# A change to a kernel

A Trainium2 kernel in raw Bass. Each change is traced through the code before it is run; then its result is given, and at the end why.

## The inputs

From the reference program:

~~~python
kernel_name = 'mk_audio_tower_d2_tok_audfeat512_r4_4d01a3'
~~~

The reference program's inputs, by name, type and shape:

~~~text
x: float32 [16, 750, 128]
L0_tok_kernel: float32 [3, 128, 384]
L0_attn_q_w: float32 [128, 128]
L0_attn_kv_w: float32 [256, 128]
L0_ffn_Wg: float32 [128, 8]
L0_ffn_W1: float32 [8, 128, 256]
L0_ffn_b1: float32 [8, 256]
L0_ffn_W2: float32 [8, 256, 128]
L0_ffn_b2: float32 [8, 128]
L1_attn_W_in: float32 [128, 512]
L1_attn_b_in: float32 [512]
L1_attn_Wq: float32 [64, 32]
L1_attn_Wk: float32 [64, 32]
L1_attn_Wv: float32 [64, 64]
L1_attn_W_out: float32 [512, 128]
L1_attn_b_out: float32 [128]
L1_ffn_gate_w: float32 [8, 128]
L1_ffn_gate_b: float32 [8]
L1_ffn_sw1: float32 [2, 512, 128]
L1_ffn_sb1: float32 [2, 512]
L1_ffn_sw2: float32 [2, 128, 512]
L1_ffn_sb2: float32 [2, 128]
L1_ffn_rw1: float32 [8, 512, 128]
L1_ffn_rb1: float32 [8, 512]
L1_ffn_rw2: float32 [8, 128, 512]
L1_ffn_rb2: float32 [8, 128]
~~~

## The kernel

This version passes the check below. Parts that the changes do not touch are left out, as marked.

~~~python
from contextlib import ExitStack
import concourse.bass as bass
from concourse import mybir
F32 = mybir.dt.float32
F32R = mybir.dt.float32r
ALU = mybir.AluOpType
ACT = mybir.ActivationFunctionType
AX = mybir.AxisListType
P = 128
B = 16
T_IN = 750
WINDOW = 3
T = T_IN - WINDOW + 1
HALF = T // 2
TILES = -(-T // P)
ROWS = [min(P, T - P * c) for c in range(TILES)]
LAST = ROWS[-1]
HALVES = [slice(0, HALF), slice(HALF, T)]
# ... lines 19 to 28 left out
def at_least(k, low):
    return not isinstance(k, int) or k >= low
def before(k, high):
    return not isinstance(k, int) or k < high
# ... lines 33 to 42 left out
    def sem(name):
        made.append(nc.alloc_semaphore(f"{name}{tag}"))
        return made[-1]
# ... lines 46 to 58 left out
def normalize(pool, g, rows, b, centred, n):
    tiles = bass.ds(b * TILES, TILES)
# ... lines 61 to 65 left out
def take_statistics(dve, g, b, tiles):
    for c in tiles:
        at = bass.ds(b * TILES + c, 1)
        dve.bn_stats(g.stats[:, at, :].rearrange("p o s -> p (o s)"), g.h[:, at, :].rearrange("p o d -> p (o d)"))
def weights_and_statistics(nc, g, jobs, tag, taken):
# ... lines 71 to 78 left out
    with ExitStack() as ctx:
        sem = semaphores(nc, ctx, "_" + tag)
        def sb(name, shape):
            return ctx.enter_context(nc.sbuf_tensor(f"{name}_{tag}", shape, F32))
# ... lines 83 to 156 left out
def turn_tiles(pe, g, turn, rows):
    for c, n in enumerate(ROWS):
        last = pe.transpose(turn[:, c // 4, (c % 4) * P:(c % 4) * P + n], rows[0:n, c, :], g.ident[0:n, 0:n])
# ... lines 160 to 179 left out
def quasi_recurrent(nc, g, x, w):
    GATES = 3
    with ExitStack() as ctx:
        def sb(name, shape, dt=F32):
            return ctx.enter_context(nc.sbuf_tensor(name, shape, dt))
        sem = semaphores(nc, ctx)
# ... lines 186 to 206 left out
        with nc.Block() as block:
            @block.sync
            def _(sp):
                sp.dma_start(w_raw[:, :, :], w.rearrange("k d n -> d k n")).then_inc(w_loaded, 16)
                def load(b, slot):
                    if at_least(b, 2):
                        sp.wait_ge(x_turned, b - 1)
                    sp.dma_start(x_rows[:, slot, 0:full_in, :],
                                 x[bass.ds(b, 1), 0:full_in * P, :].rearrange("o (c p) d -> (o p) c d", p=P)
                                 ).then_inc(x_loaded[slot], 16)
                    sp.dma_start(x_rows[0:rows_in[-1], slot, full_in, :],
                                 x[bass.ds(b, 1), full_in * P:T_IN, :].rearrange("o p d -> (o p) d")
# ... lines 219 to 221 left out
            def _(pe):
                def turn(b, slot):
                    half = b // 2 if isinstance(b, int) else None
                    pe.wait_ge(x_loaded[slot], 32 * (half + 1) if half is not None else (b - slot) * 16 + 32)
# ... lines 226 to 231 left out
                def convolve(b, slot):
                    pe.wait_ge(x_split, b + 1)
                    for gate in range(GATES):
# ... lines 235 to 237 left out
                        for h, cols in enumerate(HALVES):
                            for k in range(WINDOW):
                                for j, (a, m) in enumerate([(w_hi, x_hi), (w_hi, x_lo), (w_lo, x_hi)]):
                                    last = pe.matmul(out[:, h, 0:HALF], a[:, k, gate * P:(gate + 1) * P],
# ... lines 242 to 244 left out
                def turn_back(b, slot):
# ... lines 246 to 248 left out
                    for c, n in enumerate(ROWS):
# ... lines 250 to 263 left out
            def _(act):
# ... lines 265 to 272 left out
                def open_gates(b, slot):
                    for gate, func in enumerate([ACT.Tanh, ACT.Sigmoid, ACT.Sigmoid]):
# ... lines 275 to 277 left out
                        act.activation(gates[:, slot, gate, :].rearrange("p (h n) -> p h n", h=2),
                                       conv[gate % 2][:, :, 0:HALF], func).then_inc(gate_done, 1)
                def keep(b, slot):
                    act.wait_ge(h_turned, b + 1)
                    act.copy(g.h[:, bass.ds(b * TILES, 4), :], turn_out[:, 0, :].rearrange("p (c d) -> p c d", c=4))
                    act.copy(g.h[:, bass.ds(b * TILES + 4, 1), :], turn_out[:, 1:2, 0:P])
                    act.copy(g.h[0:LAST, bass.ds(b * TILES + 5, 1), :], turn_out[0:LAST, 1:2, P:2 * P]
# ... lines 285 to 332 left out
HEADS = 8
DH = P // HEADS
GROUPS = 2
GH = HEADS // GROUPS
UNITS = B * GROUPS
VCOLS = DH + 1
LANE = 32
def attention_inputs(nc, g, w, q_parts, k_parts, v_rows):
    SCALE = float(P) ** -0.5
    with ExitStack() as ctx:
        def sb(name, shape, dt=F32):
            return ctx.enter_context(nc.sbuf_tensor(name, shape, dt))
        sem = semaphores(nc, ctx)
# ... lines 346 to 351 left out
        rows = sb("y_rows", [P, 2, TILES, P])
# ... lines 353 to 356 left out
        v_out = sb("v_out", [P, 2, GROUPS, TILES, GH, VCOLS])
# ... lines 358 to 366 left out
        with nc.Block() as block:
# ... lines 368 to 376 left out
            def _(pe):
                def turn_rows(b, slot):
# ... lines 379 to 381 left out
                    for c, n in enumerate(ROWS):
# ... lines 383 to 385 left out
                def project(b, slot):
                    pe.wait_ge(split, b + 1)
                    for j in range(2):
                        if at_least(b, 1):
                            pe.wait_ge(lo_done[j], b)
                        for h, cols in enumerate(HALVES):
                            for k, (a, m) in enumerate([(w_hi, y_hi), (w_hi, y_lo), (w_lo, y_hi)]):
                                last = pe.matmul(proj[j][:, h, 0:HALF], a[:, j, :], m[:, slot, cols],
# ... lines 394 to 397 left out
                    for c, n in enumerate(ROWS):
# ... lines 399 to 409 left out
            def _(act):
# ... lines 411 to 416 left out
                def keep(b, slot):
                    if at_least(b, 2):
                        act.wait_ge(stored[slot], (b - slot) * (8 * STORES))
                    for j in range(2):
                        act.wait_ge(done[j], b + 1)
                        act.mul(out_hi[j][:, slot, :].rearrange("p (h n) -> p h n", h=2), proj[j][:, :, 0:HALF],
# ... lines 423 to 426 left out
                    for c, n in enumerate(ROWS):
                        last = act.copy(v_out[0:n, slot, :, c, :, 0:DH],
                                        v_proj[0:n, c // 4, (c % 4) * P:(c % 4 + 1) * P]
                                        .rearrange("p (a k d) -> p a k d", a=GROUPS, k=GH))
# ... lines 431 to 438 left out
            def _(dve):
# ... lines 440 to 445 left out
                def low(b, slot):
                    for j in range(2):
                        dve.wait_ge(hi_done[j], b + 1)
                        dve.scalar_tensor_tensor(
                            out=out_lo[j][:, slot, :].rearrange("p (h n) -> p h n", h=2), in0=proj[j][:, :, 0:HALF],
# ... lines 451 to 454 left out
                    if before(b, B - 1):
                        split_y(b + 1, 1 - slot)
                    low(b, slot)
                split_y(0, 0)
                steps(dve, B, 2, step)
            @block.sync
            def _(sp):
                def save(b, slot):
                    asker = (b + B // 2) % B
                    for j, (dram, batch) in enumerate([(q_parts, b), (k_parts, asker)]):
                        sp.wait_ge(lo_done[j], b + 1)
                        for part, src in enumerate([out_hi[j], out_lo[j]]):
                            sp.dma_start(dram[part, bass.ds(batch * P, P), :], src[:, slot, :].bitcast(F32)
                                         ).then_inc(stored[slot], 16)
                    sp.wait_ge(v_kept, b + 1)
                    sp.dma_start(v_rows[bass.ds(asker * GROUPS, GROUPS), :, :].rearrange("g p n -> p g n"),
                                 v_out[:, slot, :, :, :, :].rearrange("p g c k d -> p g (c k d)")
                                 ).then_inc(stored[slot], 16)
                steps(sp, B, 2, save)
                for slot in range(2):
                    sp.wait_ge(stored[slot], 16 * STORES * (B // 2))
def cross_attention(nc, g, w):
    with ExitStack() as ctx:
        q_parts = nc.dram_tensor("q_parts", (2, UNITS * GH * DH, T), F32, kind="Internal").ap()
        k_parts = nc.dram_tensor("k_parts", (2, UNITS * GH * DH, T), F32, kind="Internal").ap()
        v_rows = nc.dram_tensor("v_rows", (UNITS, P, TILES * GH * VCOLS), F32, kind="Internal").ap()
        attention_inputs(nc, g, w, q_parts, k_parts, v_rows)
        def sb(name, shape, dt=F32):
            return ctx.enter_context(nc.sbuf_tensor(name, shape, dt))
# ... lines 484 to 504 stand in the diff
        ring = [ctx.enter_context(nc.psum_tensor(f"to_dve{k}", [P, 512], F32)) for k in range(RING)]
# ... lines 506 to 520 stand in the diff
                    return []
                return [("probe", ahead, i) for i in range(k * SHARE, (k + 1) * SHARE)]
            out = []
            for s in range(STEPS):
                items = probes(1, s + 1) if s < STEPS - 1 else probes(2, 0)
                if s in (2, 3) and at_least(u, 1):
                    items.append(("out", -1, s - 2))
                if s == STEPS - 1 and before(u, UNITS - 1):
                    items.insert(min(len(items), 2), ("max", 1, 0))
                out.append(items)
            return out
        opening = [("probe", 0, i) for i in range(MAXES)] + [("max", 0, 0)] + [("probe", 1, i) for i in range(SHARE)]
        closing = [("out", 0, part) for part in range(2)]
        PER_UNIT = MAXES + 3
        firsts = [len(opening)]
        for u in range(UNITS):
            firsts.append(firsts[-1] + sum(len(items) for items in plan(u)))
        assert PER_UNIT % RING == 0 and all(firsts[u] == firsts[1] + (u - 1) * PER_UNIT for u in range(1, UNITS - 1))
        def number(u, s, k):
            at = sum(len(items) for items in plan(u)[:s]) + k
            if isinstance(u, int):
                return firsts[u] + at, (firsts[u] + at) % RING
            at += firsts[1] - PER_UNIT
            return u * PER_UNIT + at, at % RING
        with nc.Block() as block:
# ... lines 546 to 557 stand in the diff
                    for c0, n, rows in [(0, 4, P)] if part == 0 else [(4, 1, P), (5, 1, LAST)]:
                        h = g.h[0:rows, bass.ds((u // GROUPS) * TILES + c0, n), :].rearrange(
                            "p c (d k) -> p c k d", k=HEADS)[:, :, bass.ds((u % GROUPS) * GH, GH), :]
                        last = pool.tensor_tensor(h, h, o_rows[0:rows, c0:c0 + n, :, :], ALU.add)
                    last.then_inc(added, 1)
                with pool.Fori(0, UNITS) as u:
                    add(u, 0)
                    add(u, 1)
            @block.sync
            def _(sp):
# ... lines 568 to 578 stand in the diff
                    sp.dma_start(v_sb[slot][:, :, :, :].rearrange("p c k d -> p (c k d)"),
# ... lines 580 to 600 stand in the diff
            def _(pe):
                def await_qk(u, slot):
                    if isinstance(u, int):
                        pe.wait_ge(qk_loaded[slot], 16 * QK_LOADS * (u // SLOTS + 1))
                    else:
                        pe.wait_ge(qk_loaded[slot], (u // SLOTS) * (16 * QK_LOADS) + 16 * QK_LOADS)
                def hand_over(u, slot, item, at, bank):
                    kind, ahead, i = item
# ... lines 609 to 616 stand in the diff
                        pe.wait_ge(o_copied, unit * 2 + 2)
# ... lines 618 to 627 stand in the diff
                        first, n = PARTS[i]
                        for c in range(first, first + n):
# ... lines 630 to 644 stand in the diff
                    c = 2 * pair + m
# ... lines 646 to 663 stand in the diff
                        def some(share):
                            for item, at, bank in todo[:share]:
                                hand_over(u, slot, item, at, bank)
                            del todo[:share]
                        def sums(m):
                            if s:
# ... lines 670 to 685 stand in the diff
                for k, item in enumerate(opening):
                    hand_over(0, 0, item, k, k % RING)
                steps3(pe, UNITS, 2, 3, step)
                for m in range(2):
                    sum_one(UNITS - 1, (UNITS - 1) % SLOTS, STEPS - 1, m)
                for k, item in enumerate(closing):
                    hand_over(UNITS - 1, 0, item, firsts[UNITS] + k, (firsts[UNITS] + k) % RING)
            @block.vector
            def _(dve):
                def take(u, item, at, bank):
                    kind, ahead, i = item
# ... lines 697 to 714 stand in the diff
                    else:
                        for j, (c0, n, rows) in enumerate([(0, 4, P)] if i == 0 else [(4, 1, P), (5, 1, LAST)]):
                            first = PARTS[i][0]
                            o = ring[bank][0:rows, (c0 - first) * P:(c0 - first + n) * P].rearrange(
                                "p (c k e) -> p c k e", k=GH, e=LANE)
                            dve.reciprocal(inv[0:rows, c0:c0 + n, :], o[:, :, :, DH]).then_inc(inverted, 1)
                            dve.wait_ge(inverted, unit * 3 + (i + j + 1))
                            if at_least(unit, 1) and j == 0:
                                dve.wait_ge(added, unit * 2 + (i - 1))
                            dve.tensor_tensor(o_rows[0:rows, c0:c0 + n, :, :], o[:, :, :, 0:DH],
                                              inv[0:rows, c0:c0 + n, :].unsqueeze(3).broadcast_to([rows, n, GH, DH]),
                                              ALU.mult).then_inc(scaled, 1)
                        dve.wait_ge(scaled, unit * 3 + (1, 3)[i])
                        dve.sem_inc(used, 1)
                def step(u, slot):
# ... lines 730 to 738 stand in the diff
                    take(0, item, k, k % RING)
                steps3(dve, UNITS, 2, 3, step)
                for k, item in enumerate(closing):
                    take(UNITS - 1, item, firsts[UNITS] + k, (firsts[UNITS] + k) % RING)
            @block.scalar
            def _(act):
                def copy_o(u, half):
                    act.wait_ge(pv_done, u * STEPS + (half + 1) * (STEPS // 2))
                    if half == 0 and at_least(u, 1):
                        act.wait_ge(filled, number(u, 3, len(plan(u)[3]) - 1)[0] + 1)
# ... lines 749 to 764 stand in the diff
E_N = 8
AT = P - E_N
WIDE = AT + P
def router_logits(nc, g, wg_hi, wg_lo, bias, logits, tag, keep=None):
    with ExitStack() as ctx:
        def sb(name, shape, dt=F32):
            return ctx.enter_context(nc.sbuf_tensor(f"{name}_{tag}", shape, dt))
        def ps(name, shape):
            return ctx.enter_context(nc.psum_tensor(f"{name}_{tag}", shape, F32))
        sem = semaphores(nc, ctx, "_" + tag)
        rows = sb("r_rows", [P, 2, TILES, P]) if keep is None else None
        def rows_of(b):
            return rows[:, b % 2, :, :] if keep is None else keep[:, b * TILES:(b + 1) * TILES, 0:P]
        y_hi = sb("r_hi", [P, 2, T], F32R)
        y_lo = sb("r_lo", [P, 2, T], F32R)
        kept = sb("r_kept", [P, T])
        turn = [ps(f"r_turn{k}", [P, 2, 512]) for k in range(2)]
        sums = ps("r_sums", [P, 2, 512])
        back = ps("r_back", [P, 2, 4, P])
        OWN = 4
        centred, pool_ready = sem("r_centred"), sem("r_pool_ready")
        cleared, ready, turned, rounded, split, done, sums_kept, sums_turned = (
            sem("r_" + s) for s in ("cleared", "ready", "turned", "rounded", "split", "done", "sums_kept",
                                    "sums_turned"))
        with nc.Block() as block:
            @block.gpsimd
            def _(pool):
                for part in (wg_hi, wg_lo):
                    for around in (part[:, 0, 0:AT], part[:, 0, AT + E_N:WIDE]):
                        pool.memset(around.bitcast(F32), 0.0).then_inc(cleared, 1)
                pool.memset(logits[:, :, :, :], 0.0).then_inc(cleared, 1)
                for b in range(B):
                    if b >= 2 and keep is None:
                        pool.wait_ge(turned, b - 1)
                    tiles = slice(b * TILES + OWN, (b + 1) * TILES)
# ... lines 800 to 806 left out
            def _(pe):
# ... lines 808 to 815 left out
                for b in range(B):
# ... lines 817 to 819 left out
                    cut = slice(AT - E_N * b, AT - E_N * b + P)
                    for h, cols in enumerate(HALVES):
                        for i, (a, m) in enumerate([(wg_hi, y_hi), (wg_hi, y_lo), (wg_lo, y_hi)]):
                            last = pe.matmul(sums[:, h, 0:HALF], a[:, 0, cut], m[:, b % 2, cols],
# ... lines 824 to 826 left out
                for c, n in enumerate(ROWS):
# ... lines 828 to 837 left out
            def _(dve):
                def norm(b):
                    if b >= 2 and keep is None:
                        dve.wait_ge(turned, b - 1)
                    for c in range(OWN):
                        at = b * TILES + c
                        last = dve.tensor_scalar(rows_of(b)[:, c, :], g.h[:, at, :], g.mean[:, at:at + 1],
                                                 g.rstd[:, at:at + 1], ALU.subtract, ALU.mult)
# ... lines 846 to 854 left out
                dve.tensor_copy(kept[:, :].rearrange("p (h n) -> p h n", h=2), sums[:, :, 0:HALF]).then_inc(sums_kept, 1)
# ... lines 856 to 865 left out
def route(nc, g, logits, gates, k_tokens, k_experts, tag):
    N = B * TILES
    with ExitStack() as ctx:
        def sb(name, shape, dt=F32):
            return ctx.enter_context(nc.sbuf_tensor(f"{name}_{tag}", shape, dt))
        peak = sb("peak", [P, N])
        probs = logits
# ... lines 873 to 880 left out
        sem = semaphores(nc, ctx, "_" + tag)
# ... lines 882 to 886 left out
        with nc.Block() as block:
# ... lines 888 to 943 left out
            def _(act):
                act.wait_ge(chain, 2)
                act.activation(flat, flat, ACT.Exp).then_inc(exped, 1)
            @block.tensor
            def _(pe):
                pe.wait_ge(copied, 1)
                src = gate[:, :, :] if k_experts else probs[:, :, :, :].rearrange("p c b e -> p c (b e)")
                turn_tiles(pe, g, turn, src).then_inc(turned, 1)
def gated_ffn(nc, g, w1_hi, w1_lo, b1, w2_hi, w2_lo, b2, shared_b2, blocks, shared, gates, out, tag):
# ... lines 953 to 960 left out
    PARTS = [slice(0, 3 * P), slice(3 * P, T)]
# ... lines 962 to 971 left out
    with ExitStack() as ctx:
        def sb(name, shape, dt=F32):
            return ctx.enter_context(nc.sbuf_tensor(f"{name}_{tag}", shape, dt))
        def ps(name, shape):
            return ctx.enter_context(nc.psum_tensor(f"{name}_{tag}", shape, F32))
        sem = semaphores(nc, ctx, "_" + tag)
        rows = sb("f_rows", [P, TILES, P])
# ... lines 979 to 995 left out
        def sum_of(slot, item, h):
            place = (slot + item) % 2 if ITEMS % 2 else item % 2
            return down[place][h][:, 0:HALF]
        with nc.Block() as block:
            @block.sync
            def _(sp):
                def fetch(b, slot):
                    for e in range(E_N):
# ... lines 1004 to 1011 left out
                        sp.dma_start(gate[:, e % G_RING, :],
                                     gates[bass.ds(b * E_N + e, 1), :].broadcast_to([P, T])
                                     ).then_inc(gate_in[e % G_RING], 16)
                def store(b):
                    sp.wait_ge(returned, b * 2 + 2)
                    sp.dma_start(out[bass.ds(b, 1), 0:(TILES - 1) * P, :].rearrange("o (c p) d -> (o p) c d", p=P),
                                 g.h[:, bass.ds(b * TILES, TILES - 1), :]).then_inc(stored, 16)
                    sp.dma_start(out[bass.ds(b, 1), (TILES - 1) * P:T, :].rearrange("o p d -> (o p) d"),
                                 g.h[0:LAST, bass.ds(b * TILES + (TILES - 1), 1), :].rearrange("p o d -> p (o d)")
# ... lines 1021 to 1047 left out
            def _(pe):
                def turn_rows(b, slot, part):
# ... lines 1050 to 1053 left out
                    for c in range(3 * part, 3 * part + 3):
                        last = pe.transpose(turn[:, (c % 3) * P:(c % 3) * P + ROWS[c]], rows[0:ROWS[c], c, :],
                                            g.ident[0:ROWS[c], 0:ROWS[c]])
                    last.then_inc(turned, 1)
                def widen(b, slot, k):
                    for h, cols in enumerate(HALVES):
                        if at_least(b, 1) or k:
                            pe.wait_ge(gelu_done, b * (2 * UP) + (2 * k - 1 + h))
                        for i, (a, m) in enumerate([(w1_hi, y_hi), (w1_hi, y_lo), (w1_lo, y_hi)]):
                            last = pe.matmul(up[h][:, 0:HALF], a[:, k, :], m[:, slot, cols],
                                             start=(i == 0), stop=(i == 2))
                        last.then_inc(up_done, 1)
                def narrow(b, slot, k):
                    item = item_of(k)
                    pe.wait_ge(lo_done, b * UP + (k + 1))
                    for h, cols in enumerate(HALVES):
# ... lines 1070 to 1075 left out
                def turn_back(b, slot, part):
# ... lines 1077 to 1080 left out
                    for c in range(3 * part, 3 * part + 3):
                        last = pe.transpose(back[0:ROWS[c], c % 3, :], acc[:, slot, c * P:c * P + ROWS[c]],
# ... lines 1083 to 1104 left out
            def _(act):
# ... lines 1106 to 1111 left out
                def step(b, slot):
                    for k in range(UP):
                        if at_least(b, 1) or k >= 2:
                            act.wait_ge(lo_done, b * UP + (k - 1))
                        for h, cols in enumerate(HALVES):
                            act.wait_ge(up_done, b * (2 * UP) + (2 * k + 1 + h))
                            act.activation(hid[:, k % 2, cols], up[h][:, 0:HALF], ACT.Gelu,
# ... lines 1119 to 1129 left out
            def _(dve):
# ... lines 1131 to 1139 left out
                def take(b, slot, item):
# ... lines 1141 to 1146 left out
                    for h, cols in enumerate(HALVES):
# ... lines 1148 to 1157 left out
                def give_back(b, part):
                    dve.wait_ge(turned_back, b * 2 + (part + 1))
                    for c0, c1, n in [(0, 3, P)] if part == 0 else [(3, 5, P), (5, 6, LAST)]:
                        h = g.h[0:n, bass.ds(b * TILES + c0, c1 - c0), :]
# ... lines 1162 to 1185 left out
    clears = [c for _, _, c in loads if c is not None]
    with ExitStack() as ctx:
        sem = semaphores(nc, ctx, "_" + tag)
# ... lines 1189 to 1201 left out
def expert_choice(nc, g, w):
# ... lines 1203 to 1205 left out
    with ExitStack() as ctx:
        def sb(name, shape, dt=F32):
            return ctx.enter_context(nc.sbuf_tensor(name, shape, dt))
# ... lines 1209 to 1215 left out
        with ExitStack() as inner:
            wg_hi = inner.enter_context(nc.sbuf_tensor("c_wg_hi", [P, 1, WIDE], F32R))
            wg_lo = inner.enter_context(nc.sbuf_tensor("c_wg_lo", [P, 1, WIDE], F32R))
            logits = inner.enter_context(nc.sbuf_tensor("c_logits", [P, TILES, B, E_N], F32))
# ... lines 1220 to 1238 left out
S_HEADS = 8
S_DIM = 64
SLICES = 32
HS = S_HEADS * SLICES
def slice_weights(nc, g, w, wqk_hi, wqk_lo, fold, bias_q, bias_k, bias_out):
    with ExitStack() as ctx:
        def sb(name, shape, dt=F32):
            return ctx.enter_context(nc.sbuf_tensor(name, shape, dt))
        def psum(name, shape):
            return ctx.enter_context(nc.psum_tensor(name, shape, F32))
        sem = semaphores(nc, ctx)
# ... lines 1250 to 1273 left out
        with nc.Block() as block:
            @block.tensor
            def _(pe):
# ... lines 1277 to 1281 left out
                for h in range(S_HEADS):
                    at = slice((h % 4) * SLICES, (h % 4 + 1) * SLICES)
# ... lines 1284 to 1286 left out
                    pe.matmul(p_bo[at, h // 4, :], b_wide[:, h, 0:SLICES], wvo[:, h, :], start=True, stop=True)
                    last = pe.matmul(p_bk[at, h // 4:h // 4 + 1], wqk[:, 1, :], b_col[:, 0, h:h + 1],
# ... lines 1289 to 1315 left out
def slice_attention(nc, g, w, slots):
    with ExitStack() as ctx:
        def sb(name, shape, dt=F32):
            return ctx.enter_context(nc.sbuf_tensor(name, shape, dt))
        sem = semaphores(nc, ctx)
# ... lines 1321 to 1327 left out
        rows = sb("d_rows", [P, 2, TILES, P])
# ... lines 1329 to 1352 left out
        PLACE = {"y": (A, 0), "k0": (A, 1), "out": (A, 2),
# ... lines 1354 to 1356 left out
        LEFT = {"kt0": 0, "qt0": 1, "kt1": 0, "qt1": 1, "out": 0}
        ROUND = {A: 3, B_: 3, C: 3, D: 1}
        START = {A: 2, B_: 1, C: 1, D: 1}
        def place(job, b):
            pair, at = PLACE[job]
            if job in AHEAD:
                if isinstance(b, int) and b == 0:
                    return pair, AHEAD[job]
                return pair, b * ROUND[pair] + (START[pair] - ROUND[pair] + at)
            if isinstance(b, int) and b == B - 1:
                at = LEFT[job]
            return pair, b * ROUND[pair] + (START[pair] + at)
        def free(eng, job, b):
            pair, before_it = place(job, b)
            if not (isinstance(before_it, int) and before_it == 0):
                eng.wait_ge(used[pair], before_it)
        def over(eng, job, b):
            pair, before_it = place(job, b)
            eng.wait_ge(used[pair], before_it + 1)
        K_PARTS, Q_PARTS = [(0, 4), (4, 2)], [(4, 2), (0, 4)]
        Q_BANKS = [PD[:, :].unsqueeze(1), PC[:, :, :]]
        with nc.Block() as block:
            @block.gpsimd
            def _(pool):
# ... lines 1381 to 1387 left out
                def scale_q(b, slot):
                    for part, (c, n) in enumerate(Q_PARTS):
                        pool.wait_ge(q_inverted, b * 2 + (part + 1))
                        at = slice(c * S_HEADS, (c + n) * S_HEADS)
                        q = q_sb[:, slot, at, :]
                        pool.tensor_tensor(q, q, q_sum[:, slot, at].unsqueeze(2).broadcast_to(
# ... lines 1394 to 1415 left out
            def _(pe):
# ... lines 1417 to 1420 left out
                def k_proj(b, slot, j):
# ... lines 1422 to 1424 left out
                    for h, cols in enumerate(HALVES):
                        for i, (a, m) in enumerate([(wqk_hi, y_hi), (wqk_hi, y_lo), (wqk_lo, y_hi)]):
                            last = pe.matmul((PA, PB)[j][:, h, 0:HALF], a[:, 1, j * P:(j + 1) * P], m[:, slot, cols],
                                             start=(i == 0), stop=(i == 2))
                    last.then_inc(k_done, 1)
                def q_proj(b, slot, part):
                    free(pe, f"q{part}", b)
                    c0, n_tiles = Q_PARTS[part]
                    for c in range(c0, c0 + n_tiles):
                        n, at = ROWS[c], c - c0
                        out = Q_BANKS[part][0:n, at // 2, (at % 2) * HS:(at % 2 + 1) * HS]
# ... lines 1436 to 1440 left out
                def k_turn(b, part):
# ... lines 1442 to 1445 left out
                    for c in range(c0, c0 + n_tiles):
                        at = c - c0
                        for j in range(2):
                            last = pe.transpose((PB, PC)[part][0:ROWS[c], at // 2, (at % 2) * HS + j * P:
                                                               (at % 2) * HS + (j + 1) * P],
                                                k_exp[:, j, c * P:c * P + ROWS[c]], g.ident[:, :])
                    last.then_inc(k_turned, 1)
                def ky_sum(b, slot):
# ... lines 1454 to 1457 left out
                    for c, n in enumerate(ROWS):
# ... lines 1459 to 1469 left out
                def q_turn(b, slot, j):
# ... lines 1471 to 1473 left out
                    for c, n in enumerate(ROWS):
# ... lines 1475 to 1478 left out
                def output(b):
# ... lines 1480 to 1483 left out
                    for c, n in enumerate(ROWS):
# ... lines 1485 to 1515 left out
            def _(dve):
# ... lines 1517 to 1519 left out
                def k_peak(b, j):
                    dve.wait_ge(k_done, b * 2 + (j + 1))
                    dve.tensor_reduce(k_neg[:, j:j + 1], (PA, PB)[j][:, :, 0:HALF], AX.XY, ALU.max, negate=True
# ... lines 1523 to 1529 left out
                def q_centre(b, slot, part):
                    dve.wait_ge(q_done, b * 2 + (part + 1))
                    c, n = Q_PARTS[part]
                    at = slice(c * S_HEADS, (c + n) * S_HEADS)
                    src = Q_BANKS[part].rearrange("p a (h s) -> p (a h) s", s=SLICES)
                    dve.tensor_reduce(q_peak[:, at], src, AX.X, ALU.max).then_inc(q_peaked, 1)
# ... lines 1536 to 1538 left out
                    dve.tensor_tensor(q_sb[:, slot, at, :], src, q_peak[:, at].unsqueeze(2).broadcast_to(
                        [P, n * S_HEADS, SLICES]), ALU.subtract).then_inc(used[(D, C)[part]], 1)
                def q_total(b, slot, part):
                    c, n = Q_PARTS[part]
                    at = slice(c * S_HEADS, (c + n) * S_HEADS)
                    dve.wait_ge(q_exped, b * 2 + (part + 1))
                    dve.tensor_reduce(q_sum[:, slot, at], q_sb[:, slot, at, :], AX.X, ALU.add).then_inc(q_summed, 1)
                    dve.wait_ge(q_summed, b * 2 + (part + 1))
                    dve.reciprocal(q_sum[:, slot, at], q_sum[:, slot, at]).then_inc(q_inverted, 1)
# ... lines 1548 to 1559 left out
                def add(b):
                    dve.wait_ge(out_done, b + 1)
                    for c0, c1, n in [(0, 4, P), (4, 5, P), (5, 6, LAST)]:
                        h = g.h[0:n, bass.ds(b * TILES + c0, c1 - c0), :]
# ... lines 1564 to 1597 left out
            def _(act):
# ... lines 1599 to 1611 left out
                def k_exps(b, slot, j):
# ... lines 1613 to 1615 left out
                    act.activation(k_exp[:, j, :].rearrange("p (h n) -> p h n", h=2), (PA, PB)[j][:, :, 0:HALF],
                                   ACT.Exp, bias=k_shift[:, j:j + 1], accum_out=k_sum[:, slot, j:j + 1]
# ... lines 1618 to 1623 left out
                def q_exps(b, slot, part):
# ... lines 1625 to 1627 left out
                    act.activation(q, q, ACT.Exp).then_inc(q_exped, 1)
# ... lines 1629 to 1656 left out
UNIT = HID_E // P
SHARED = 2
REC = 4 * HID_E + 8
def expert_records(nc, g, w, records):
# ... lines 1661 to 1663 left out
    with ExitStack() as ctx:
        def sb(name, shape, dt=F32):
            return ctx.enter_context(nc.sbuf_tensor(name, shape, dt))
        sem = semaphores(nc, ctx, "_rec")
        raw = sb("rec_raw", [P, RING, UNIT, P])
        parts = sb("rec_parts", [P, RING, 2, UNIT, P], F32R)
# ... lines 1670 to 1678 left out
        with nc.Block() as block:
            @block.sync
            def _(sp):
                def store(j):
                    e, side = pieces[j]
                    sp.wait_ge(lo_done, j + 1)
                    sp.dma_start(records[e, :, side * 2 * HID_E:(side + 1) * 2 * HID_E],
                                 parts[:, j % RING, :, :, :].bitcast(F32).rearrange("p a k d -> p (a k d)")
# ... lines 1687 to 1718 left out
            def _(act):
                for j in range(len(pieces)):
# ... lines 1721 to 1723 left out
                    act.copy(parts[:, j % RING, 0, :, :], turn[j % RING][:, :, :]).then_inc(hi_done, 1)
            @block.vector
            def _(dve):
# ... lines 1727 to 1731 left out
                for j in range(len(pieces)):
                    dve.wait_ge(hi_done, j + 1)
                    dve.tensor_tensor(parts[:, j % RING, 1, :, :], turn[j % RING][:, :, :],
                                      parts[:, j % RING, 0, :, :].bitcast(F32), ALU.subtract).then_inc(lo_done, 1)
def dispatch(nc, g, logits, rows, places, second, table):
# ... lines 1737 to 1739 left out
    with ExitStack() as ctx:
        def sb(name, shape, dt=F32):
            return ctx.enter_context(nc.sbuf_tensor(f"p_{name}", shape, dt))
        def ps(name, shape):
            return ctx.enter_context(nc.psum_tensor(f"p_{name}", shape, F32))
        sem = semaphores(nc, ctx, "_p")
# ... lines 1746 to 1773 left out
        with nc.Block() as block:
# ... lines 1775 to 1850 left out
            def _(act):
                act.wait_ge(chain, 2)
                act.activation(flat, flat, ACT.Exp).then_inc(exped, 1)
# ... lines 1854 to 1862 left out
def experts(nc, g, records, slots, sums, rows, places, second, table, w1_hi, w1_lo, w2_hi, w2_lo, b1, b2, out):
# ... lines 1864 to 1879 left out
    with ExitStack() as ctx:
        def sb(name, shape, dt=F32):
            return ctx.enter_context(nc.sbuf_tensor(f"m_{name}", shape, dt))
        def ps(name, shape):
            return ctx.enter_context(nc.psum_tensor(f"m_{name}", shape, F32))
        sem = semaphores(nc, ctx, "_x")
# ... lines 1886 to 1926 left out
        with nc.Block() as block:
            @block.sync
            def _(sp):
# ... lines 1930 to 1935 left out
                def fetch_weights(i):
# ... lines 1937 to 1939 left out
                    sp.dma_start(weights[:, i % WEIGHTS, :].bitcast(F32),
                                 records[bass.ds(owner, 1), :, :].rearrange("o p c -> (o p) c")
# ... lines 1942 to 1978 left out
            def _(pool):
                for k in range(TOP):
# ... lines 1981 to 1985 left out
                    for n in range(N):
                        top = ROWS[n % TILES]
                        pool.indirect_dma_start(out=slots, out_offset=bass.IndirectOffsetOnAxis(
                            ap=places[0:top, k, n:n + 1], axis=0), in_=rows[0:top, n, :], in_offset=None
                            ).then_inc(scattered, 16)
                for i in range(ROUTED):
                    pool.wait_ge(returned, routed_at[i] + 1)
                    for q in range(SUB):
                        pool.indirect_dma_start(out=sums, out_offset=bass.IndirectOffsetOnAxis(
# ... lines 1995 to 2129 left out
def mixture(nc, g, w, slots, out):
    N = B * TILES
    BLOCKS = SHARED * UNIT
    with ExitStack() as ctx:
        def sb(name, shape, dt=F32):
            return ctx.enter_context(nc.sbuf_tensor(name, shape, dt))
# ... lines 2136 to 2142 left out
        rows = sb("e_rows", [P, N, RECORD])
# ... lines 2144 to 2146 left out
        with ExitStack() as inner:
# ... lines 2148 to 2150 left out
            logits = inner.enter_context(nc.sbuf_tensor("e_logits", [P, TILES, B, E_N], F32))
# ... lines 2152 to 2203 left out
~~~

## The check

Each version is built for the chip and then run in the instruction-level simulator with its race detector on. The run must end, and the outputs must be finite and agree with the reference within bounds. A version can fail by a data race, a semaphore race, a deadlock, NaN or inf, wrong values, a read of memory that it has not written, or a refusal by the build. The simulator fills memory that was never written with NaN and refuses most reads of bytes that still belong to an earlier tile.

## Change 1, to the kernel above

~~~diff
--- before.py
+++ after.py
@@ -484,21 +484,22 @@
         sem = semaphores(nc, ctx)
         SLOTS = 3
         PAD = TILES * P
-        PARTS_ROWS = 4 * DH
-        MAX_ROW = P - 1
+        PAIRS = GH // 2
+        LOWER = P // 2
+        MAX_ROW = 3 * DH
         STEPS = 2 * (TILES // 2)
         MAXES = GH * TILES * 2
         SHARE = MAXES // STEPS
         RING = 3
-        q_stack = [sb(f"q_stack{k}", [P, GH, PAD], F32R) for k in range(SLOTS)]
-        k_stack = [sb(f"k_stack{k}", [P, GH, PAD], F32R) for k in range(SLOTS)]
+        q_stack = [sb(f"q_stack{k}", [P, PAIRS, PAD], F32R) for k in range(SLOTS)]
+        k_stack = [sb(f"k_stack{k}", [P, PAIRS, T], F32R) for k in range(SLOTS)]
         v_sb = [sb(f"v_sb{k}", [P, TILES, GH, VCOLS]) for k in range(SLOTS)]
-        probs = sb("probs", [P, 2, GH, 2, HALF])
-        part_max = sb("part_max", [P, GH, TILES, 2])
+        probs = sb("probs", [P, 2, 2, GH, HALF])
+        part_max = sb("part_max", [P, 2, PAIRS, TILES, 2])
         neg_max = sb("neg_max", [P, GH * TILES])
         max_rows = sb("max_rows", [GH * TILES, P], F32R)
         o_cols = sb("o_cols", [P, T])
-        ones = sb("ones", [1, GH, T])
+        ones = sb("ones", [1, PAIRS, T])
         inv = sb("inv", [P, TILES, GH])
         o_rows = sb("o_rows", [P, TILES, GH, DH])
         score = [ctx.enter_context(nc.psum_tensor(f"score{k}", [P, 2, 512], F32)) for k in range(2)]
@@ -506,15 +507,17 @@
         o_sum = ctx.enter_context(nc.psum_tensor("o_sum", [P, 512], F32))
         qk_loaded = [sem(f"qk_loaded{k}") for k in range(SLOTS)]
         v_loaded = [sem(f"v_loaded{k}") for k in range(SLOTS)]
-        ones_placed = [sem(f"ones_placed{k}") for k in range(SLOTS)]
-        row_loaded, padded, q_padded, ones_made, zeroed = (
-            sem("row_loaded"), sem("padded"), sem("q_padded"), sem("ones_made"), sem("zeroed"))
+        ones_placed = sem("ones_placed")
+        row_loaded, ones_made, zeroed = sem("row_loaded"), sem("ones_made"), sem("zeroed")
         filled, used = sem("ring_filled"), sem("ring_used")
         negated, rows_ready = sem("negated"), sem("rows_ready")
         score_done, prob_done, pv_done = sem("score_done"), sem("prob_done"), sem("pv_done")
         o_copied, inverted, scaled, added = sem("o_copied"), sem("inverted"), sem("scaled"), sem("added")
-        QK_LOADS = 8
+        QK_LOADS = 12
+        ROW_LOADS = 2
         PARTS = [(0, 4), (4, 2)]
+        def probe_of(i):
+            return i // (4 * TILES), (i // 4) % TILES, (i // 2) % 2, i % 2
         def plan(u):
             def probes(ahead, k):
                 if not before(u, UNITS - ahead):
@@ -546,12 +549,6 @@
             @block.gpsimd
             def _(pool):
                 pool.memset(ones[:, :, :], 1.0).then_inc(ones_made, 1)
-                pool.wait_ge(ones_made, 1)
-                for k in range(SLOTS):
-                    pool.memset(k_stack[k][0:PARTS_ROWS, :, T:PAD].bitcast(F32), 0.0).then_inc(padded, 1)
-                    pool.wait_ge(padded, 2 * k + 1)
-                    pool.memset(k_stack[k][PARTS_ROWS:P, :, :].bitcast(F32), 0.0).then_inc(padded, 1)
-                    pool.wait_ge(padded, 2 * k + 2)
                 def add(u, part):
                     pool.wait_ge(scaled, u * 3 + (1, 3)[part])
                     first, count = PARTS[part]
@@ -568,11 +565,14 @@
                 def load_qk(u, slot):
                     if at_least(u, SLOTS):
                         sp.wait_ge(score_done, u * (STEPS * GH) - (SLOTS - 1) * STEPS * GH)
-                    for stack, dram, parts in [(q_stack, q_parts, (0, 1, 0, 1)), (k_stack, k_parts, (0, 1, 1, 0))]:
+                    for stack, dram, parts in [(q_stack, q_parts, (0, 0, 1)), (k_stack, k_parts, (0, 1, 0))]:
                         for r, part in enumerate(parts):
-                            sp.dma_start(stack[slot][r * DH:(r + 1) * DH, :, 0:T].bitcast(F32),
-                                         dram[part, bass.ds(u * (GH * DH), GH * DH), :].rearrange("(k d) n -> d k n", k=GH)
-                                         ).then_inc(qk_loaded[slot], 16)
+                            heads = dram[part, bass.ds(u * (GH * DH), GH * DH), :].rearrange(
+                                "(j k d) n -> k d j n", j=PAIRS, k=2)
+                            for k in range(2):
+                                at = k * LOWER + r * DH
+                                sp.dma_start(stack[slot][at:at + DH, :, 0:T].bitcast(F32), heads[k, :, :, :]
+                                             ).then_inc(qk_loaded[slot], 16)
                 def load_v(u, slot):
                     if at_least(u, SLOTS):
                         sp.wait_ge(pv_done, u * STEPS - (SLOTS - 1) * STEPS)
@@ -580,21 +580,26 @@
                                  v_rows[bass.ds(u, 1), :, :].rearrange("o p n -> (o p) n")).then_inc(v_loaded[slot], 16)
                 def place_row(u, slot):
                     sp.wait_ge(rows_ready, u + 1)
-                    sp.dma_start(q_stack[slot][MAX_ROW:P, :, :].bitcast(F32).rearrange("o k (c p) -> o (k c) p", p=P),
-                                 max_rows[:, :].bitcast(F32)).then_inc(row_loaded, 16)
+                    for k in range(2):
+                        at = k * LOWER + MAX_ROW
+                        sp.dma_start(q_stack[slot][at:at + 1, :, :].bitcast(F32).rearrange("o j (c p) -> o (j c) p", p=P),
+                                     max_rows[k * PAIRS * TILES:(k + 1) * PAIRS * TILES, :].bitcast(F32)
+                                     ).then_inc(row_loaded, 16)
                 def step(u, slot):
                     if before(u, UNITS - 2):
                         load_qk(u + 2, (slot + 2) % SLOTS)
                         load_v(u + 2, (slot + 2) % SLOTS)
                     if before(u, UNITS - 1):
                         place_row(u + 1, (slot + 1) % SLOTS)
-                for k in range(SLOTS):
-                    sp.wait_ge(padded, 2 * k + 2)
-                    sp.dma_start(k_stack[k][MAX_ROW:P, :, 0:T].bitcast(F32), ones[:, :, :]).then_inc(ones_placed[k], 16)
-                    sp.wait_ge(q_padded, k + 1)
-                    if k < 2:
-                        load_qk(k, k)
-                        load_v(k, k)
+                for k in range(2):
+                    load_qk(k, k)
+                    load_v(k, k)
+                sp.wait_ge(ones_made, 1)
+                for slot in range(SLOTS):
+                    for k in range(2):
+                        at = k * LOWER + MAX_ROW
+                        sp.dma_start(k_stack[slot][at:at + 1, :, :].bitcast(F32), ones[:, :, :]
+                                     ).then_inc(ones_placed, 16)
                 place_row(0, 0)
                 steps3(sp, UNITS, 2, 3, step)
             @block.tensor
@@ -609,8 +614,6 @@
                     unit, its_slot = u + ahead, (slot + ahead) % SLOTS
                     if kind == "probe" and i == 0:
                         await_qk(unit, its_slot)
-                        if isinstance(unit, int) and unit < SLOTS:
-                            pe.wait_ge(ones_placed[its_slot], 16)
                     if kind == "max":
                         pe.wait_ge(negated, unit + 1)
                     if kind == "out" and i == 0:
@@ -618,10 +621,11 @@
                     if at_least(at, RING):
                         pe.wait_ge(used, at - (RING - 1))
                     if kind == "probe":
-                        head, c, half = i // (2 * TILES), (i // 2) % TILES, i % 2
+                        j, c, half, k = probe_of(i)
+                        rows = slice(k * LOWER, k * LOWER + MAX_ROW)
                         last = pe.matmul(ring[bank][0:ROWS[c], 0:HALF],
-                                         q_stack[its_slot][0:MAX_ROW, head, c * P:c * P + ROWS[c]],
-                                         k_stack[its_slot][0:MAX_ROW, head, HALVES[half]], start=True, stop=True)
+                                         q_stack[its_slot][rows, j, c * P:c * P + ROWS[c]],
+                                         k_stack[its_slot][rows, j, HALVES[half]], start=True, stop=True)
                     elif kind == "max":
                         last = pe.transpose(ring[bank][0:GH * TILES, 0:P], neg_max[:, :], g.ident[:, :])
                     else:
@@ -630,15 +634,16 @@
                             last = pe.transpose(ring[bank][0:ROWS[c], (c - first) * P:(c - first + 1) * P],
                                                 o_cols[:, c * P:c * P + ROWS[c]], g.ident[:, :])
                     last.then_inc(filled, 1)
-                def score_one(u, slot, s, head):
-                    e = s * GH + head
+                def score_two(u, slot, s, m, j):
+                    e = s * GH + m * PAIRS + j
                     half, pair = divmod(s, TILES // 2)
+                    c = 2 * pair + m
                     if at_least(u, 1) or e >= 2:
                         pe.wait_ge(prob_done, u * (STEPS * GH) + (e - 1))
-                    for m in range(2):
-                        c = 2 * pair + m
-                        last = pe.matmul(score[e % 2][:, m, 0:HALF], k_stack[slot][:, head, c * P:(c + 1) * P],
-                                         q_stack[slot][:, head, HALVES[half]], start=True, stop=True)
+                    for k in range(2):
+                        rows = slice(k * LOWER, k * LOWER + MAX_ROW + 1)
+                        last = pe.matmul(score[e % 2][0:ROWS[c], k, 0:HALF], k_stack[slot][rows, j, c * P:c * P + ROWS[c]],
+                                         q_stack[slot][rows, j, HALVES[half]], start=True, stop=True)
                     last.then_inc(score_done, 1)
                 def sum_one(u, slot, s, m):
                     half, pair = divmod(s, TILES // 2)
@@ -646,18 +651,19 @@
                     if s == 0 and m == 0:
                         pe.wait_ge(v_loaded[slot], 16 * (u // SLOTS + 1) if isinstance(u, int) else
                                    (u // SLOTS) * 16 + 16)
-                    if m == 0:
-                        pe.wait_ge(prob_done, u * (STEPS * GH) + (s + 1) * GH)
-                        if pair == 0 and (at_least(u, 1) or half):
-                            pe.wait_ge(o_copied, u * 2 + half)
+                    pe.wait_ge(prob_done, u * (STEPS * GH) + (s * GH + (m + 1) * PAIRS))
+                    if m == 0 and pair == 0 and (at_least(u, 1) or half):
+                        pe.wait_ge(o_copied, u * 2 + half)
                     for head in range(GH):
                         last = pe.matmul(o_sum[head * LANE:head * LANE + VCOLS, 0:HALF],
-                                         v_sb[slot][0:ROWS[c], c, head, :], probs[0:ROWS[c], s % 2, head, m, :],
+                                         v_sb[slot][0:ROWS[c], c, head, :], probs[0:ROWS[c], s % 2, m, head, :],
                                          start=(c == 0), stop=(c == TILES - 1))
                     if m == 1:
                         last.then_inc(pv_done, 1)
                 def step(u, slot):
-                    pe.wait_ge(row_loaded, u * 16 + 16)
+                    pe.wait_ge(row_loaded, u * (16 * ROW_LOADS) + 16 * ROW_LOADS)
+                    if not at_least(u, 1):
+                        pe.wait_ge(ones_placed, 16 * 2 * SLOTS)
                     items = plan(u)
                     for s in range(STEPS):
                         todo = [(item, *number(u, s, k)) for k, item in enumerate(items[s])]
@@ -670,16 +676,15 @@
                                 sum_one(u, slot, s - 1, m)
                             elif at_least(u, 1):
                                 sum_one(u - 1, (slot + 2) % SLOTS, STEPS - 1, m)
-                        score_one(u, slot, s, 0)
+                        score_two(u, slot, s, 0, 0)
                         some(2)
-                        score_one(u, slot, s, 1)
-                        some(1)
+                        score_two(u, slot, s, 0, 1)
+                        some(2)
                         sums(0)
                         some(2)
-                        score_one(u, slot, s, 2)
-                        some(1)
-                        score_one(u, slot, s, 3)
-                        some(1)
+                        score_two(u, slot, s, 1, 0)
+                        some(2)
+                        score_two(u, slot, s, 1, 1)
                         sums(1)
                         some(len(todo))
                 pe.wait_ge(zeroed, 2)
@@ -697,18 +702,18 @@
                     unit = u + ahead
                     dve.wait_ge(filled, at + 1)
                     if kind == "probe":
-                        head, c, half = i // (2 * TILES), (i // 2) % TILES, i % 2
+                        j, c, half, k = probe_of(i)
                         if i == 0 and at_least(unit, 1):
                             dve.wait_ge(negated, unit)
-                        dve.tensor_reduce(part_max[0:ROWS[c], head, c, half:half + 1], ring[bank][0:ROWS[c], 0:HALF],
+                        dve.tensor_reduce(part_max[0:ROWS[c], k, j, c, half:half + 1], ring[bank][0:ROWS[c], 0:HALF],
                                           AX.X, ALU.max).then_inc(used, 1)
                         if i == MAXES - 1:
                             dve.wait_ge(used, at + 1)
-                            dve.tensor_reduce(neg_max[:, :], part_max[:, :, :, :].rearrange("p k c h -> p (k c) h"),
+                            dve.tensor_reduce(neg_max[:, :], part_max[:, :, :, :, :].rearrange("p k j c h -> p (k j c) h"),
                                               AX.X, ALU.max, negate=True).then_inc(negated, 1)
                     elif kind == "max":
                         if at_least(unit, 1):
-                            dve.wait_ge(row_loaded, unit * 16)
+                            dve.wait_ge(row_loaded, unit * (16 * ROW_LOADS))
                         dve.tensor_copy(max_rows[:, :], ring[bank][0:GH * TILES, 0:P]).then_inc(rows_ready, 1)
                         dve.wait_ge(rows_ready, unit + 1)
                         dve.sem_inc(used, 1)
@@ -730,9 +735,7 @@
                     for s, items in enumerate(plan(u)):
                         for k, item in enumerate(items):
                             take(u, item, *number(u, s, k))
-                for k in range(SLOTS):
-                    dve.memset(q_stack[k][PARTS_ROWS:P, :, :].bitcast(F32), 0.0).then_inc(q_padded, 1)
-                dve.memset(part_max[:, :, :, :], 0.0).then_inc(zeroed, 1)
+                dve.memset(part_max[:, :, :, :, :], 0.0).then_inc(zeroed, 1)
                 dve.memset(o_sum[:, :], 0.0).then_inc(zeroed, 1)
                 dve.wait_ge(zeroed, 2)
                 for k, item in enumerate(opening):
@@ -749,16 +752,18 @@
                     act.copy(o_cols[:, HALVES[half]], o_sum[:, 0:HALF]).then_inc(o_copied, 1)
                 def step(u, slot):
                     for s in range(STEPS):
-                        for head in range(GH):
-                            e = s * GH + head
+                        for k in range(GH):
+                            e = s * GH + k
+                            m, j = divmod(k, PAIRS)
+                            n = ROWS[2 * (s % (TILES // 2)) + m]
                             act.wait_ge(score_done, u * (STEPS * GH) + (e + 1))
                             if at_least(u, 1) or s >= 2:
                                 act.wait_ge(pv_done, u * STEPS + (s - 1))
-                            act.activation(probs[:, s % 2, head, :, :], score[e % 2][:, :, 0:HALF], ACT.Exp
+                            act.activation(probs[0:n, s % 2, m, 2 * j:2 * j + 2, :], score[e % 2][0:n, :, 0:HALF], ACT.Exp
                                            ).then_inc(prob_done, 1)
-                            if head == 0 and s == 1 and at_least(u, 1):
+                            if k == 0 and s == 1 and at_least(u, 1):
                                 copy_o(u - 1, 1)
-                            if head == 0 and s == 4:
+                            if k == 0 and s == 4:
                                 copy_o(u, 0)
                 steps3(act, UNITS, 2, 3, step)
                 copy_o(UNITS - 1, 1)
~~~

### Trace

**Step 1, the hunks in order.**
- Constants and tensors: `PAIRS`=2, `LOWER`=64, `MAX_ROW`=48. `q_stack` becomes [128,2,768] and `k_stack` [128,2,748]. `probs`, `part_max` and `ones` get new shapes.
- Semaphores: `ones_placed` is now single, `padded` and `q_padded` are gone. `QK_LOADS`=12, `ROW_LOADS`=2, and `probe_of` is new.
- Pool: the k_stack memsets and their waits go.
- SP `load_qk`: three parts, two partition halves.
- SP `place_row`: two DMAs. The prologue loads first, then places ones in three slots.
- PE `hand_over`: the ones wait goes and the probe operands are rows 0:48 or 64:112.
- PE `score_one` becomes `score_two`. `sum_one` waits and indexes by m. `step` gets new waits and shares.
- DVE: `part_max` indices, the `row_loaded` multiple, and the q memsets removed.
- ACT: order (m, j), output rows 0:n.

**Step 2, the head mapping.** DRAM rows `(j k d) n -> k d j n` put head 2j+k at partitions 64k + 16r + d, column group j. Source `heads[k]` is [16,2,748] and the destination `[at:at+DH, :, 0:T]` is [16,2,748]. Part r pairs q (hi,hi,lo) with k (hi,lo,hi), giving hi·hi + hi·lo + lo·hi. Only lo·lo is dropped, which is a product of two residuals and small. Scores for k land in `score[..][.., k, ..]`, and ACT writes them to `probs[.., m, 2*j:2*j+2, :]`, so head 2j+k holds its own data. `sum_one` reads `probs[.., m, head, :]` with `v_sb[.., c, head, :]`, which agrees.

**Step 3, do the maxima reach the right rows?** `probe_of(i)` for i=0: (0,0,0,0); i=1: k=1; i=23: (0,5,1,1); i=24: j=1; i=47: (1,5,1,1). All 48 combinations appear once. `part_max[.., k, j, c, half]` reduces to column 12k+6j+c. Transposed, rows 12k..12k+11 go to partition 64k+48 through `"o j (c p) -> o (j c) p"`, a [1,12,128] contiguous view. This is the same pair (k, j), same tile. Columns 748:768 of that row come from the zeroed `part_max` rows 108:128 and are never read by scores.

**Step 4, which bytes are read unwritten now that the memsets are gone?** Probes read rows 0:48 and 64:112, columns below 748, all filled by `load_qk`. Scores read 49 rows, 0:49 and 64:113. Row 48/112 of k_stack is ones, of q_stack the maximum row. k_stack columns are cut by `c * P:c * P + ROWS[c]`, ending at 640+108=748. Rows 49:64 and 113:128 are in no operand. In tile 5, scores write 108 partitions, ACT reads `0:n` with n=`ROWS[2 * (s % 3) + m]`=108 for s=2,5 and m=1, and `sum_one` reads `0:ROWS[c]`. `o_sum` keeps its memset for the gaps between heads. No NaN source remains.

**Step 5, are loads counted rightly?** Two stacks × 3 parts × 2 halves = 12 DMAs, 192 per load. `await_qk` for unit 0 waits 192; for unit 3, 384. The full sum is demanded, so partial completions of several DMAs cannot satisfy it. Could the next load of the slot add to it early? `load_qk(u+2)` waits `score_done` ≥ 24u, so unit u-1 has finished its scores and its load wait is past. The wait closes it, and it also orders its probe reads, issued earlier on PE; the Trainium skill says matmuls complete in program order.

**Step 6, the ones.** Pool memsets [1,2,748] and increments `ones_made`; SP waits 1, then issues 3×2 DMAs, 96 in total. PE waits 96 only under `if not at_least(u, 1)`, hence only for integer u=0. Does that run? The definition of `steps3` is left out, but `number` for a register u uses `firsts[1]`, which is wrong for u=0, so the passing code needs u=0 peeled. Nothing else writes rows 48 and 112 of k_stack. Probes before that wait touch only rows 0:48 and 64:112.

**Step 7, the maximum rows.** PE at u=0 waits `row_loaded` 32, at u=1 64, at u=31 1024. Both DMAs of unit u are needed. `place_row(u+1)` waits `rows_ready` u+2, which follows the max item handed over in PE step u, s=5, after that step's wait. So no early increment helps. DVE overwrites `max_rows` for unit after `row_loaded` ≥ 32·unit, both reads of it landed. The overwritten q row was last read by unit u-2; `score_done` ≥ 24u stands before it in SP's step. At u=30 no load is issued, but u=29 already required 696, unit 28 included.

**Step 8, score and probability handshakes.** e = 4s+2m+j on PE; ACT's k=2m+j is the same order. e=2 waits `prob_done` 1, so e=0 has been drained; e=23 at u=5 waits 120+22. `sum_one(s, m)` needs 4s+2m+2: for s=0, m=0 it is 2, m=1 it is 4. It is issued in step s+1 after two (or four) scores, where 4(s+1) is already required. ACT at s=2 waits `pv_done` 1, the sum of step 0 issued in PE step 1. Buffer s%2 is therefore free.

**Step 9, copies and a possible cycle.** For u≥1, `sum_one(u,·,0,0)` waits `o_copied` 2u. It stands after scores e=4,5; ACT does `copy_o(u-1, 1)` after e=4, needing `pv_done` 6u, produced in PE step 0. For half 1, PE in step 4 waits 2u+1 after e=16; ACT copies there with `pv_done` 6u+3 from step 3, and `filled` from the last item of step 3, flushed by `some(len(todo))`. No cycle. The ring's number sequence is unchanged: 48+3=51 items, and both PE and DVE walk it in list order. Four `some(2)` calls plus the flush lose nothing.

**Step 10, row tiles and PSUM.** The matmuls now start at partition 0 or 64, both allowed by the Trainium skill's "TensorE: Matmul & The Clock Gate", with stationary and moving on the same partitions. The PSUM page warns that different row tiles writing one bank × quadrant at once collide. Can they here? Within `score_two`, k picks the bank (`[.., k, 0:HALF]`, 2 KiB apart), and a later score into it waits `prob_done`. Successive probes k=0,1 take neighbouring ring banks; reuse waits `used` at-2. `o_sum` takes contractions starting at 0 with 128 or 108 rows only. The collision has no site. One increment on the last of the two matmuls suffices, since they finish in order.

**Step 11, operands.** Widths 374, one bank each; the ACT input [n,2,374] spans two banks of fp32. `tensor_reduce` views are 3-D after grouping contiguous dims. SBUF use shrinks. No removed name (`PARTS_ROWS`, `padded`, `q_padded`) survives in the printed lines.

**Step 12, weighing.** No fault was found. The riskiest new access is the pair of score matmuls on different row halves, closed by the k bank index and the `prob_done` wait. Next is the 49-row read without padding, closed by the `ones_placed` 96 and `row_loaded` waits. The residual doubt is how the builder treats F32R operands at partition 64. The forecast is a pass.

Verdict before the run: it passes the check (chance of passing: 85 in 100).

### Result

The version passed the check. It also gave the right result on a Trainium2 chip.

## Why change 1 passed

A near version failed with a semaphore race:

~~~text
SemaphoreRace: SP (I-6940) clears semaphore 150:ones_placed2 from 32 to 0 but is not ordered after these increments of it, which may then land after it:
  SP (I-2006) (incremented it to 16)
  SP (I-2007) (incremented it to 32)
~~~

From that version to this one:

~~~diff
--- before.py
+++ after.py
@@ -508,5 +508,5 @@
         qk_loaded = [sem(f"qk_loaded{k}") for k in range(SLOTS)]
         v_loaded = [sem(f"v_loaded{k}") for k in range(SLOTS)]
-        ones_placed = [sem(f"ones_placed{k}") for k in range(SLOTS)]
+        ones_placed = sem("ones_placed")
         row_loaded, ones_made, zeroed = sem("row_loaded"), sem("ones_made"), sem("zeroed")
         filled, used = sem("ring_filled"), sem("ring_used")
@@ -600,5 +600,5 @@
                         at = k * LOWER + MAX_ROW
                         sp.dma_start(k_stack[slot][at:at + 1, :, :].bitcast(F32), ones[:, :, :]
-                                     ).then_inc(ones_placed[slot], 16)
+                                     ).then_inc(ones_placed, 16)
                 place_row(0, 0)
                 steps3(sp, UNITS, 2, 3, step)
@@ -663,6 +663,6 @@
                 def step(u, slot):
                     pe.wait_ge(row_loaded, u * (16 * ROW_LOADS) + 16 * ROW_LOADS)
-                    if isinstance(u, int) and u < SLOTS:
-                        pe.wait_ge(ones_placed[slot], 32)
+                    if not at_least(u, 1):
+                        pe.wait_ge(ones_placed, 16 * 2 * SLOTS)
                     items = plan(u)
                     for s in range(STEPS):
~~~

The easiest place to break was the ones row, placed by six DMAs that SP issues and does not wait for. The guard is `pe.wait_ge(ones_placed, 16 * 2 * SLOTS)` under `if not at_least(u, 1)`: PE demands all 96 before its first scores, so every slot's row has landed and every increment has been observed.

The near version had one semaphore per slot, awaited only under `isinstance(u, int) and u < SLOTS`. The message says SP's clear of `ones_placed2` from 32 to 0 is not ordered after its two increments, I-2006 and I-2007. So slot 2 was never awaited. Likely `steps3`, whose body is left out, hands `step` a register by u=2, and the `isinstance` test is false there. Slot 2's score reads of its ones row then had no wait on `ones_placed2` itself either; the message reports no race there.

In the kernel before the change a similar test stood in `hand_over` on `unit = u + ahead`. Integer u=0 with ahead 2 gave integer unit 2, so slot 2 was awaited. Moving the test to `step` lost that.

The deciding rule, that a clear must be ordered after every earlier increment of the semaphore, comes from the message. That a DMA's data has landed only at its full count comes from the skill page on DMA.

In `score_two` the row halves at partitions 0 and 64 are kept apart by the bank index k, and the `prob_done` wait guards the bank's reuse; in the probes the `used` wait keeps them apart. The chip run gave the right result.

The trace in hindsight. The forecast was right. Step 6 decided it: six DMAs, 3×2×16 = 96, all awaited by PE at integer u=0. It did not consider the clear of the semaphore at the end, which the same wait also orders.

The recounts agree: 192 per load, `row_loaded` 1024 at u=31, 696 at u=29, 51 items per unit.

Step 6 inferred the peeled u=0 from `number`, as `steps3` is left out. Step 12's doubt about F32R operands at partition 64 is settled by the build and the chip result.

To carry over. When a wait on a one-time semaphore moves inside a loop whose index may be a register, list each semaphore's increments and find a wait that really executes for every slot, since an `isinstance(u, int)` guard can silently skip the last one.
